# Moving the last two batches' Strassen row sums (`t_sum`) from the GpSimd queue to the Vector engine at the attention/FFN seam

A Trainium2 kernel in raw Bass, reviewed for correctness before it was run.

## The reference

~~~python
import numpy as np
import jax
import jax.numpy as jnp
def _softmax(x, axis=-1):
    return jax.nn.softmax(x, axis=axis)
def _gelu(x):
    return jax.nn.gelu(x, approximate=True)
def _silu(x):
    return jax.nn.silu(x)
def _sigmoid(x):
    return jax.nn.sigmoid(x)
def _layernorm(x, axis=-1, eps=1e-05):
    m = jnp.mean(x, axis=axis, keepdims=True)
    v = jnp.var(x, axis=axis, keepdims=True)
    return (x - m) / jnp.sqrt(v + eps)
def _scatter_add(tgt, idx, src, axis=0):
    return tgt.at[idx].add(src)
def _segment_sum(src, seg, n):
    return jax.ops.segment_sum(src, seg, n)
kernel_name = 'mk_xattn_ffn_d1_seqx_r4_dfd509'
def setup_inputs(seed: int=0):
    np.random.seed(seed)
    _w = jnp.asarray
    def _rec_inputs():
        import jax
        import jax.numpy as jnp
        _rk = jax.random.key(seed)
        x = -7.109e-05 + 0.9999 * jax.random.normal(jax.random.fold_in(_rk, 1), (8, 256, 1024), jnp.float32)
        _lenS = 256 - jax.random.randint(jax.random.fold_in(_rk, 7), (8,), 0, max(1, 256 // 4) + 1, jnp.int32)
        _lenS2 = 256 - jax.random.randint(jax.random.fold_in(_rk, 8), (8,), 0, max(1, 256 // 4) + 1, jnp.int32)
        _ctx_4096P = jax.random.normal(jax.random.fold_in(_rk, 11), (8, 16, 1024), jnp.float32)
        _ctx_4096c = jax.random.dirichlet(jax.random.fold_in(_rk, 511), 0.3 * jnp.ones((16,), jnp.float32), (8, 256))
        _ctx_4096t = jnp.einsum('bsk,bkd->bsd', _ctx_4096c, _ctx_4096P)
        _ctx_4096t = _ctx_4096t * jax.lax.rsqrt(jnp.mean(jnp.square(_ctx_4096t)) + 1e-12) * 0.953939
        ctx_4096 = -2.6191e-05 + 0.999952 * (_ctx_4096t + 0.3 * jax.random.normal(jax.random.fold_in(_rk, 611), (8, 256, 1024), jnp.float32))
        return (x, ctx_4096)
    x, ctx_4096 = _rec_inputs()
    def _L0_xattn_setup():
        import jax, jax.numpy as jnp
        import numpy as np
        TEXT_DIM = 1024
        FEATURE_DIM = 1024
        def _xavier_uniform(key, shape):
            fan_in, fan_out = (shape[1], shape[0])
            limit = float(np.sqrt(6.0 / (fan_in + fan_out)))
            return jax.random.uniform(key, shape, jnp.float32, -limit, limit)
        key = jax.random.key(seed)
        k1, k2, k3, k4 = jax.random.split(key, 4)
        text = jax.random.normal(k1, (8, 512, TEXT_DIM), jnp.float32)
        features = jax.random.normal(k2, (8, 144, FEATURE_DIM), jnp.float32)
        Wq = _xavier_uniform(k3, (FEATURE_DIM, TEXT_DIM))
        bq = jnp.zeros((FEATURE_DIM,), jnp.float32)
        Wk = _xavier_uniform(k4, (FEATURE_DIM, FEATURE_DIM))
        bk = jnp.zeros((FEATURE_DIM,), jnp.float32)
        return {'text': text, 'features': features, 'Wq': Wq, 'bq': bq, 'Wk': Wk, 'bk': bk}
    _L0_xattn_all = _L0_xattn_setup()
    _L0_xattn_in = {k: v for k, v in _L0_xattn_all.items() if k in ('Wq', 'bq', 'Wk', 'bk')}
    del _L0_xattn_all
    def _L0_ffn_setup():
        import jax, jax.numpy as jnp
        import numpy as np
        BLOCK = 64
        NF4_CODE = jnp.array([-1.0, -0.6961928009986877, -0.5250730514526367, -0.39491748809814453, -0.28444138169288635, -0.18477343022823334, -0.09105003625154495, 0.0, 0.07958029955625534, 0.16093020141124725, 0.24611230194568634, 0.33791524171829224, 0.44070982933044434, 0.5626170039176941, 0.7229568362236023, 1.0], dtype=jnp.float32)
        def dequant_nf4(q, absmax, shape):
            w = NF4_CODE[q.reshape(-1)]
            w = w.reshape(-1, BLOCK) * absmax[:, None]
            return w.reshape(shape)
        key = jax.random.key(seed)
        ks = jax.random.split(key, 7)
        HD, M = (1024, 3584)
        nblk = HD * M // BLOCK
        x = jax.random.normal(ks[0], (2, 512, HD), dtype=jnp.float32)
        gate_q = jax.random.randint(ks[1], (M, HD), 0, 16, dtype=jnp.int32)
        up_q = jax.random.randint(ks[2], (M, HD), 0, 16, dtype=jnp.int32)
        down_q = jax.random.randint(ks[3], (HD, M), 0, 16, dtype=jnp.int32)
        gate_absmax = jax.random.uniform(ks[4], (nblk,), dtype=jnp.float32) * 0.05
        up_absmax = jax.random.uniform(ks[5], (nblk,), dtype=jnp.float32) * 0.05
        down_absmax = jax.random.uniform(ks[6], (nblk,), dtype=jnp.float32) * 0.05
        return {'x': x, 'gate_q': gate_q, 'gate_absmax': gate_absmax, 'up_q': up_q, 'up_absmax': up_absmax, 'down_q': down_q, 'down_absmax': down_absmax}
    _L0_ffn_all = _L0_ffn_setup()
    _L0_ffn_in = {k: v for k, v in _L0_ffn_all.items() if k in ('gate_q', 'gate_absmax', 'up_q', 'up_absmax', 'down_q', 'down_absmax')}
    del _L0_ffn_all
    return {'x': x, 'ctx_4096': ctx_4096, 'L0_xattn_Wq': _L0_xattn_in['Wq'], 'L0_xattn_bq': _L0_xattn_in['bq'], 'L0_xattn_Wk': _L0_xattn_in['Wk'], 'L0_xattn_bk': _L0_xattn_in['bk'], 'L0_ffn_gate_q': _L0_ffn_in['gate_q'], 'L0_ffn_gate_absmax': _L0_ffn_in['gate_absmax'], 'L0_ffn_up_q': _L0_ffn_in['up_q'], 'L0_ffn_up_absmax': _L0_ffn_in['up_absmax'], 'L0_ffn_down_q': _L0_ffn_in['down_q'], 'L0_ffn_down_absmax': _L0_ffn_in['down_absmax']}
def reference(x, ctx_4096, L0_xattn_Wq, L0_xattn_bq, L0_xattn_Wk, L0_xattn_bk, L0_ffn_gate_q, L0_ffn_gate_absmax, L0_ffn_up_q, L0_ffn_up_absmax, L0_ffn_down_q, L0_ffn_down_absmax):
    import jax
    import jax.numpy as jnp
    def _L0_xattn_ref(text, features, Wq, bq, Wk, bk):
        import jax, jax.numpy as jnp
        import numpy as np
        TEXT_DIM = 1024
        FEATURE_DIM = 1024
        def _xavier_uniform(key, shape):
            fan_in, fan_out = (shape[1], shape[0])
            limit = float(np.sqrt(6.0 / (fan_in + fan_out)))
            return jax.random.uniform(key, shape, jnp.float32, -limit, limit)
        Q = jnp.einsum('btx,dx->btd', text, Wq) + bq
        K = jnp.einsum('bpx,dx->bpd', features, Wk) + bk
        scale = 1.0 / jnp.sqrt(jnp.asarray(K.shape[-1], K.dtype))
        scores = jnp.einsum('btd,bpd->btp', Q, K) * scale
        attn = jax.nn.softmax(scores, axis=-1)
        attended = jnp.einsum('btp,bpd->btd', attn, features)
        return attended
    def _L0_ffn_ref(x, gate_q, gate_absmax, up_q, up_absmax, down_q, down_absmax):
        import jax, jax.numpy as jnp
        import numpy as np
        BLOCK = 64
        NF4_CODE = jnp.array([-1.0, -0.6961928009986877, -0.5250730514526367, -0.39491748809814453, -0.28444138169288635, -0.18477343022823334, -0.09105003625154495, 0.0, 0.07958029955625534, 0.16093020141124725, 0.24611230194568634, 0.33791524171829224, 0.44070982933044434, 0.5626170039176941, 0.7229568362236023, 1.0], dtype=jnp.float32)
        def dequant_nf4(q, absmax, shape):
            w = NF4_CODE[q.reshape(-1)]
            w = w.reshape(-1, BLOCK) * absmax[:, None]
            return w.reshape(shape)
        HD = x.shape[-1]
        M = gate_q.shape[0]
        Wg = dequant_nf4(gate_q, gate_absmax, (M, HD))
        Wu = dequant_nf4(up_q, up_absmax, (M, HD))
        Wd = dequant_nf4(down_q, down_absmax, (HD, M))
        g = jnp.einsum('bsh,mh->bsm', x, Wg)
        u = jnp.einsum('bsh,mh->bsm', x, Wu)
        h = jax.nn.silu(g) * u
        return jnp.einsum('bsm,hm->bsh', h, Wd)
    x = x + _L0_xattn_ref(_layernorm(x, axis=-1), ctx_4096, L0_xattn_Wq, L0_xattn_bq, L0_xattn_Wk, L0_xattn_bk)
    x = x + _L0_ffn_ref(_layernorm(x, axis=-1), L0_ffn_gate_q, L0_ffn_gate_absmax, L0_ffn_up_q, L0_ffn_up_absmax, L0_ffn_down_q, L0_ffn_down_absmax)
    return x
_drawn_inputs = setup_inputs
def setup_inputs(seed=0):
    import zlib
    import numpy as np
    out = dict(_drawn_inputs(seed))
    spreads = {'L0_xattn_bq': (0.0, 0.423), 'L0_xattn_bk': (0.0, 0.8)}
    factors = {}
    for name, (base, spread) in spreads.items():
        noise = np.random.default_rng([zlib.crc32(name.encode()), seed]).standard_normal(out[name].shape)
        drawn = base * np.exp(spread * noise) if base else spread * noise
        out[name] = jnp.asarray(drawn.astype(out[name].dtype))
    for name, factor in factors.items():
        out[name] = (out[name] * factor).astype(out[name].dtype)
    return out
~~~

## The kernel before

This version passed the check below.

Parts that the change does not touch are left out, as marked.

~~~python
from contextlib import ExitStack
import numpy as np
import concourse.bass as bass
from concourse import mybir
ALU = mybir.AluOpType
ACT = mybir.ActivationFunctionType
AX = mybir.AxisListType
F32 = mybir.dt.float32
F16 = mybir.dt.float16
BF16 = mybir.dt.bfloat16
I32 = mybir.dt.int32
P = 128
BANK = 512
BATCH, SEQ, DIM = 8, 256, 1024
HID = 3584
QBLOCK = 64
TOK = BATCH * SEQ
KT = DIM // P
NT = TOK // P
TB = SEQ // P
CH = HID // P
KB = DIM // QBLOCK
MB = HID // QBLOCK
EPS = 1e-5
SCORE_SCALE = float(DIM) ** -0.5
X_SCALE = 1024.0
W_SCALE = 1024.0
H_BOUND_SCALE = 2.0 ** -7
A_BOUND = 2.0 ** 15
W_BOUND = 2.0 ** 15
R_BOUND = 2.0 ** 15
K_BOUND = 2.0 ** 14
P_SCALE = 1024.0
TINY = 1e-15
RSQRT_SEED = 0x5F3759DF + 0x3FC00000
CUBIC_STEPS = 2
ZERO_CODE = 7.0
FACTORS = [
# ... lines 39 to 44 left out
SQUARES = [(0, 0), (1, 0), (0, 1), (1, 1), (2, 0), (3, 0), (2, 1), (3, 1), (2, 2), (3, 2)]
READY = [max(n for n, (f, _) in enumerate(SQUARES) if f == i) + 1 for i in range(len(FACTORS))]
NF = len(FACTORS)
OPS = len(SQUARES)
STEPS = NF + 1
SQ_RING = 4
Q_RING, HALF_RING, SLOTS = 3, 5, 9
ROW_BANK, COL_BANK = 4, 3
PARTS = ((0, 0), (0, 1), (1, 0))
HALVES = DIM // BANK
PRODUCTS = 7
Y_RING = 4
NBLK = TOK // BANK
PAIRS = BATCH // 2
X2_SCALE = 512.0
T_RING = 4
T_PLACES = ((0, 8, 16, 24, 32, 40, 48), (96, 80, 56, 64, 72, 104, 88))
LATE = tuple((BATCH - 3, j) for j in (3, 5, 4, 6)) + tuple((BATCH - 2, j) for j in (3, 5, 0, 1, 2, 4, 6)) + tuple((BATCH - 1, j) for j in (0, 3, 5, 1, 2, 4, 6))
LATE_BANKS = (0, 1, 0, 1, 5, 1, 5, 1, 5, 1, 5, 1, 5, 7, 0, 7, 0, 7)
STORED = 7 * (BATCH - 3) + 3
LATE_SLOTS = 11
STAGES = CH
PIECES = 7
SPLIT_STEPS = 14
QUADRANTS = ((0, 0), (1, 0), (1, 1), (0, 1))
A11, A21, A22, A12, SUM_1, SUM_2, SUM_3, SUM_4 = range(8)
PIECE_BUF = (A11, SUM_1, SUM_2, A12, SUM_3, SUM_4, A22)
GATE_UP_UNITS = 4 * STAGES
GATE_UP_PIECES = PIECES * STAGES
DOWN_UNITS = HALVES * CH
FIRST_SLOTS = PIECES
SLOT_COUNT = 2 * PIECES * STAGES
CH_PAIRS = CH // 2
H_A11, H_A22, H_S1, H_A12, H_S3, H_S2, H_S4 = range(PRODUCTS)
FORM_HI_AT = {H_A11: 8, H_A22: 10, H_S1: 13, H_A12: 15, H_S3: 17, H_S2: 19, H_S4: 21}
FORM_SUM_AT = (12, 14, 16, 18)
P1, P5, P6, P2, P7, P3, P4 = range(PRODUCTS)
EVICTS = (P2, P7, P3, P4)
GROUP_FORM = (H_A11, H_A12, H_S4, H_S1, H_S2, H_S3, H_A22)
GROUP_QUAD = (0, 1, 2, 3, 3, 0, 1)
GROUP_SUM = (None, None, None, None, 0, 1, 2)
GROUP_OUT = (None, (0, 0), (0, 1), (1, 0), (0, 1), (1, 1), (1, 0))
FRESH_GROUPS, KEPT_GROUPS, ROW_GROUPS, PRE_GROUPS, PART_OF = (0, 2, 3), (2, 3), (1, 4, 5, 6), (4, 5, 6), {4: 2, 6: 3}
SAVED_IN_W = 2
CREDIT, FULL, FORMS_END = (9, 14), (35, 50), 9
DOWN_STEPS = PRODUCTS * CH_PAIRS
DOWN_SQ_RING = 6
ATTEND_PHASES = 10
HIDDEN_PHASE = ATTEND_PHASES * BATCH
DOWN_PHASE = HIDDEN_PHASE + SLOT_COUNT
# ... lines 95 to 111 left out
def other_work(k):
# ... lines 113 to 115 left out
    return dve, act
def wait(eng, sem, count):
    if count > 0:
        eng.wait_ge(sem, count)
def ring_count(n, ring):
    return 16 * (n // ring + 1)
# ... lines 122 to 172 left out
class Units:
    def __init__(self, nc, stack):
        def sb(name, shape, dt):
            return stack.enter_context(nc.sbuf_tensor(name, shape, dt))
        def sem(name):
            return stack.enter_context(nc.semaphore(name))
# ... lines 179 to 209 left out
def turn_piece(nc, sp, un, t, z):
# ... lines 211 to 219 left out
    sp.dma_start(dst, un.halves[:, z % HALF_RING, :, :].rearrange("p a c -> p (a c)"), transpose=True).then_inc(
        un.s_turned[z % HALF_RING], 16)
def turned(eng, un, z):
    eng.wait_ge(un.s_turned[z % HALF_RING], ring_count(z, HALF_RING))
def square_place(un, u, f):
    n = (NF * (u - GATE_UP_UNITS) + f) % DOWN_SQ_RING
# ... lines 226 to 251 left out
def factor(nc, dve, un, t, u, i):
    chunk, mat, half, buf = unit_place(u)
    if i > 0:
# ... lines 255 to 263 left out
        nc.vector.scalar_tensor_tensor(out=out, in0=square_place(un, u, i - 1), scalar=FACTORS[i - 1][1],
                                       in1=un.w[:, buf, :], op0=ALU.add, op1=ALU.mult).then_inc(un.s_fac, 1)
        return
    if mat < 2:
# ... lines 268 to 275 left out
    nc.vector.scalar_tensor_tensor(out=un.w[:, buf, :].rearrange("p (b j) -> p b j", j=QBLOCK),
                                   in0=un.q[:, u % Q_RING, :].rearrange("p (b j) -> p b j", j=QBLOCK), scalar=-ZERO_CODE,
                                   in1=s, op0=ALU.add, op1=ALU.mult).then_inc(un.s_fac, 1)
def difference(nc, dve, un, t, v):
    dve.wait_ge(un.s_fac, STEPS * (GATE_UP_UNITS + v + 1))
    w = un.w[:, v % 4, :]
    nc.vector.tensor_tensor(w, w, t.saved[v - 3 * CH_PAIRS], ALU.subtract).then_inc(un.s_dif, 1)
def unit_done(eng, un, v):
    if v < 3 * CH_PAIRS:
        eng.wait_ge(un.s_fac, STEPS * (GATE_UP_UNITS + v + 1))
    else:
        eng.wait_ge(un.s_dif, v - 3 * CH_PAIRS + 1)
def combine(nc, dve, un, stage, out, left, right, op):
    wait(dve, un.s_wlo, last_piece_in(out, PIECES * stage) + 1)
# ... lines 290 to 306 left out
def piece_lo(nc, dve, un, t, z):
# ... lines 308 to 311 left out
    nc.vector.scalar_tensor_tensor(out=un.halves[:, z % HALF_RING, 1, :], in0=source_of(un, t, z), scalar=1.0,
                                   in1=un.halves[:, z % HALF_RING, 0, :], op0=ALU.mult, op1=ALU.subtract).then_inc(un.s_wlo, 1)
def decode_dve(nc, dve, un, t):
    for stage in range(STAGES):
# ... lines 316 to 521 left out
PLAN = Plan()
SUM_AT = [4 * CH_PAIRS - 4 + n for n in range(3 * CH_PAIRS)]
# ... lines 524 to 532 left out
def xattn_ffn_kernel(nc, x, ctx, Wq, bq, Wk, bk, gate_q, gate_absmax, up_q, up_absmax, down_q, down_absmax, out, ys, xs, hs, yp):
    with ExitStack() as whole:
        def sb(name, shape, dt):
            return whole.enter_context(nc.sbuf_tensor(name, shape, dt))
        def sem(name):
            return whole.enter_context(nc.semaphore(name))
# ... lines 539 to 547 left out
        T = sb("T", [P, 112 * KB_16], F16)
# ... lines 549 to 562 left out
        t.ps = whole.enter_context(nc.psum_tensor("ps", [P, 8, BANK], F32))
# ... lines 564 to 611 left out
        with ExitStack() as attn:
            def sba(name, shape, dt):
                return attn.enter_context(nc.sbuf_tensor(name, shape, dt))
# ... lines 615 to 653 left out
def prepare(nc, t, un):
    with ExitStack() as st:
        def sb(name, shape, dt):
            return st.enter_context(nc.sbuf_tensor(name, shape, dt))
        def sem(name):
            return st.enter_context(nc.semaphore(name))
        ps = t.ps
        BANKS = [COL_BANK, *range(ROW_BANK, ROW_BANK + HALVES)]
        BANKS += [i for i in range(KT) if i not in BANKS]
        XQ = 4
        EARLY_SUMS = 4
        SPLITS_FIRST = 6
        BY_BANK, BIAS_AT = 2, 6
# ... lines 667 to 713 left out
        with nc.Block() as block:
# ... lines 715 to 777 left out
            def _(pool):
                nc.gpsimd.memset(t.ident[:, :], 0.0).then_inc(s_id, 1)
                nc.gpsimd.memset(ones[:, :], 1.0).then_inc(s_id, 1)
                pool.wait_ge(s_id, 2)
                nc.gpsimd.affine_select(out=t.ident[:, :], in_=t.ident[:, :], compare_op=ALU.not_equal, fill=1.0, base=0,
                                        pattern=[[-1, P]], channel_multiplier=1).then_inc(s_id, 1)
                pool.wait_ge(s_top, 1)
                nc.gpsimd.partition_all_reduce(topall[:, 2:5], top[:, 2:5], P, bass.bass_isa.ReduceOp.max).then_inc(s_topall, 1)
                pool.wait_ge(s_top, 2)
                nc.gpsimd.partition_all_reduce(topall[:, 0:2], top[:, 0:2], P, bass.bass_isa.ReduceOp.max).then_inc(s_topall, 1)
                pool.wait_ge(s_kmax, 1)
                nc.gpsimd.partition_all_reduce(t.kall[:, :], t.kmax[:, :], P, bass.bass_isa.ReduceOp.max)
# ... lines 790 to 829 left out
            def _(dve):
# ... lines 831 to 835 left out
                def lo_parts(h, scale):
                    for n, i in enumerate(BANKS):
                        dve.wait_ge(s_ahi, h * KT + n + 1)
                        cols = slice(h * BANK, (h + 1) * BANK)
                        nc.vector.scalar_tensor_tensor(out=t.A[:, 1, i, cols], in0=ps[:, i, :], scalar=scale,
                                                       in1=t.A[:, 0, i, cols], op0=ALU.mult, op1=ALU.subtract).then_inc(s_alo, 1)
                def bias_sums(k):
                    for j, row in enumerate((wq(k), wk(k))):
# ... lines 844 to 846 left out
                        else:
                            link(nc.vector.scalar_tensor_tensor(out=sums[:, j, :], in0=row, scalar=b, in1=sums[:, j, :],
                                                                op0=ALU.mult, op1=ALU.add))
                def unit_scales():
                    dve.wait_ge(s_abs, 48)
# ... lines 852 to 894 left out
                link(nc.vector.tensor_scalar(t.a_out[:, :], topall[:, 2:3], topall[:, 3:4], None, ALU.mult))
                link(nc.vector.tensor_scalar(t.r_out[:, :], topall[:, 2:3], DIM, topall[:, 4:5], ALU.mult, ALU.add))
                link(nc.vector.tensor_scalar(t.r_out[:, :], t.r_out[:, :], topall[:, 3:4], DIM / R_BOUND, ALU.mult, ALU.mult))
                link(nc.vector.reciprocal(t.r_in[:, :], t.r_out[:, :]))
                nc.vector.tensor_scalar(t.a_out[:, :], t.a_out[:, :], t.r_in[:, :], DIM / (A_BOUND * X_SCALE), ALU.mult, ALU.mult)
                for k in range(KT):
                    dve.wait_ge(s_split_hi, k + 1)
                    for j, (wt, split) in enumerate(((wq(k), wq16(k)), (wk(k)[:, BANK:DIM], wk16(k)))):
                        last = nc.vector.scalar_tensor_tensor(out=split[:, 1, :], in0=wt, scalar=w_in[:, j:j + 1], in1=split[:, 0, :],
                                                              op0=ALU.mult, op1=ALU.subtract)
                    last.then_inc(s_split_lo, 1)
                    if k < KT - 1:
# ... lines 907 to 918 left out
                nc.vector.tensor_reduce(t.kmax[:, :], t.keys[:, :, :], axis=AX.XY, op=ALU.max,
                                        apply_absolute_value=True).then_inc(s_kmax, 1)
                dve.wait_ge(s_xdev, NT)
                link(nc.vector.tensor_scalar(t.mv[:, :, 1], xdev[:, :], 1.0 / DIM, None, ALU.mult))
                for _ in rsqrt(nc, t.rstd[:, :], t.mv[:, :, 1], t.guess[:, :], t.var[:, :], X_SCALE, link):
                    pass
                nc.vector.scalar_tensor_tensor(out=t.shift[:, :], in0=t.mv[:, :, 0], scalar=-1.0, in1=t.rstd[:, :], op0=ALU.mult, op1=ALU.mult)
                dve.wait_ge(s_split_used, 5)
                for i in range(TB):
                    nc.vector.tensor_scalar(t.xn[:, i, :], x_tile(i), t.mv[:, i, 0:1], t.rstd[:, i:i + 1], ALU.subtract, ALU.mult)
                lo_parts(1, A_IN_2)
def y_rows(t, b):
    return t.yr[:, b % TB] if b < BATCH - 1 else t.xn
def y_moments(nc, dve, t, b, s_bn):
    for i in range(TB):
        for h in range(HALVES):
            last = nc.vector.bn_stats(t.stats[:, i, h, :], y_rows(t, b)[:, i, h * BANK:(h + 1) * BANK])
    last.then_inc(s_bn, 1)
def y_scales(nc, dve, t, b, link):
    wait(dve, t.s_yn, TB * b)
    for i in range(TB):
        last = nc.vector.bn_aggr(t.mv2[:, i, :], t.stats[:, i, :, :].rearrange("p a b -> p (a b)"))
    link(last)
    for _ in rsqrt(nc, t.rstd2[:, :], t.mv2[:, :, 1], t.guess2[:, :], t.var2[:, :], X2_SCALE, link):
        pass
    nc.vector.scalar_tensor_tensor(out=t.shift2[:, :], in0=t.mv2[:, :, 0], scalar=-1.0, in1=t.rstd2[:, :], op0=ALU.mult,
                                   op1=ALU.mult).then_inc(t.s_yscale, 1)
def y_normalise(nc, act, t, b, i):
    act.wait_ge(t.s_yscale, b + 1)
    wait(act, t.s_tlo, min(PIECES * b, STORED))
    wait(act, t.s_tp, sum(row < b for row, _ in LATE))
    nc.scalar.activation(t.yn[:, i].rearrange("p h d -> p (h d)"), y_rows(t, b)[:, i, :], ACT.Identity,
                         scale=t.rstd2[:, i:i + 1], bias=t.shift2[:, i:i + 1]).then_inc(t.s_yn, 1)
def t_sum(nc, pool, t, b, n):
    pool.wait_ge(t.s_yn, TB * (b + 1))
    B11, B21, B12, B22 = (t.yn[:, i, h, :] for i in range(TB) for h in range(HALVES))
    if n == 0:
        nc.gpsimd.tensor_tensor(t.tb[:, 0, :], B12, B11, ALU.subtract).then_inc(t.s_tadd, 1)
    elif n == 1:
        pool.wait_ge(t.s_tadd, 4 * b + 1)
        nc.gpsimd.tensor_tensor(t.tb[:, 1, :], B22, t.tb[:, 0, :], ALU.subtract).then_inc(t.s_tadd, 1)
    elif n == 2:
        nc.gpsimd.tensor_tensor(B12, B22, B12, ALU.subtract).then_inc(t.s_tadd, 1)
    else:
        pool.wait_ge(t.s_tadd, 4 * b + 2)
        nc.gpsimd.tensor_tensor(t.tb[:, 2, :], B21, t.tb[:, 1, :], ALU.subtract).then_inc(t.s_tadd, 1)
def t_rows(t, j):
    return (t.yn[:, 0, 0, :], t.tb[:, 0, :], t.tb[:, 1, :], t.yn[:, 0, 1, :], t.yn[:, 1, 0, :], t.yn[:, 1, 1, :], t.tb[:, 2, :])[j]
def t_rows_due(eng, t, b, j):
    if j in (0, 3, 5):
        eng.wait_ge(t.s_yn, TB * b + (1 if j < 5 else 2))
    else:
        eng.wait_ge(t.s_tadd, 4 * b + {1: 1, 2: 2, 4: 3, 6: 4}[j])
def t_hi(nc, act, t, b, j):
    n = PIECES * b + j
    t_rows_due(act, t, b, j)
    wait(act, t.s_tt[n % T_RING], 16 * (n // T_RING))
    nc.scalar.copy(t.t16[:, n % T_RING, 0, :], t_rows(t, j)).then_inc(t.s_thi, 1)
def t_lo(nc, dve, t, b, j):
    n = PIECES * b + j
    dve.wait_ge(t.s_thi, n + 1)
    nc.vector.scalar_tensor_tensor(out=t.t16[:, n % T_RING, 1, :], in0=t_rows(t, j), scalar=1.0, in1=t.t16[:, n % T_RING, 0, :],
                                   op0=ALU.mult, op1=ALU.subtract).then_inc(t.s_tlo, 1)
def t_turn(nc, sp, t, b, j):
    n = PIECES * b + j
    sp.wait_ge(t.s_tlo, n + 1)
    wait(sp, t.s_ts[n % T_RING], 16 * (n // T_RING))
    sp.dma_start(t.tst[:, n % T_RING].rearrange("p a k m -> p (a k) m"), t.t16[:, n % T_RING].rearrange("p a d -> p (a d)"), transpose=True).then_inc(t.s_tt[n % T_RING], 16)
def t_turned(eng, t, n):
    eng.wait_ge(t.s_tt[n % T_RING], ring_count(n, T_RING))
def t_store(nc, sp, t, n):
    t_turned(sp, t, n)
    sp.dma_start(t.xs[n % PIECES, :, n // PIECES, :], t.tst[:, n % T_RING].rearrange("p a k m -> p (a k m)")).then_inc(
        t.s_ts[n % T_RING], 16)
def t_stored(eng, t, n):
    eng.wait_ge(t.s_ts[n % T_RING], ring_count(n, T_RING))
def t_load(nc, pool, t, side, j):
    batches = [b for b in range(PAIRS * side, PAIRS * (side + 1)) if (b, j) not in LATE]
    for b in batches:
        t_stored(pool, t, PIECES * b + j)
    nc.gpsimd.dma_start(t.T[side][j][:, 0:len(batches), :], t.xs[j, :, batches[0]:batches[-1] + 1, :]).then_inc(t.s_T[side][j], 16)
def late_turn(nc, pe, t, m):
    b, j = LATE[m]
# ... lines 1002 to 1012 left out
def late_lo(nc, dve, t, m):
    b, j = LATE[m]
    dve.wait_ge(t.s_tph, m + 1)
    nc.vector.tensor_tensor(t.Tp[1][j][:, b - PAIRS, 1], t.ps[:, LATE_BANKS[m], :].rearrange("p (k t) -> p k t", k=4),
                            t.Tp[1][j][:, b - PAIRS, 0], ALU.subtract).then_inc(t.s_tpl, 1)
def attend(nc, t, un, streams, then, st):
    def sb(name, shape, dt):
        return st.enter_context(nc.sbuf_tensor(name, shape, dt))
    def sem(name):
        return st.enter_context(nc.semaphore(name + "_a"))
# ... lines 1023 to 1025 left out
    R_RING, R_BANKS = 4, (2, 3, 6, 7)
# ... lines 1027 to 1041 left out
    XG = TB * HALVES
    ATT = TB * HALVES
    LAST_ATT_BANKS = (6, 7, 3, 6)
    KEYS_HI_AT = (2, 3)
    PROBS_AT = 1
    LAST = BATCH - 1
    BY_DMA = (1, 2)
# ... lines 1049 to 1071 left out
    def sync(sp):
# ... lines 1073 to 1097 left out
        def step(b):
# ... lines 1099 to 1120 left out
            if b >= 2:
                if more:
                    sp.wait_ge(t.s_yn, TB * (c + 1))
                    sp.wait_ge(t.s_store, 16 * (c + 1))
                else:
                    sp.wait_ge(s_t, x_groups(b + 1))
                    sp.wait_ge(s_dot, TB * BATCH)
                sp.dma_start(y_rows(t, b)[:, :, :], t.x_t[:, TB * b:TB * (b + 1), :]).then_inc(s_xr[b % TB], 16)
            units_due(base + 8)
            if b >= 2:
                t_next(c, 2)
            if b > 0:
                store_y(b - 1)
            if b >= 2 and more:
                t_next(c, 3)
            units_due(base + 9)
            if b >= 2 and more:
                t_next(c, 4)
        for u in range(Q_RING):
            load_unit(nc, sp, un, t, u)
        for b in range(BATCH):
            step(b)
        for n in range(STORED - 2, STORED):
            t_store(nc, sp, t, n)
        store_y(LAST)
    def gpsimd(pool):
        def step(b):
            for o in range(KT):
                pool.wait_ge(s_rev, KT * b + o + 1)
                if b == LAST and o == KT - 1:
                    t_load(nc, pool, t, 0, 0)
                nc.gpsimd.tensor_tensor(RT[:, 1, o, :], R32[:, o % R_RING, :], RT[:, 0, o, :], ALU.subtract).then_inc(s_rlo, 1)
                if b >= 2 and o >= 5:
                    t_sum(nc, pool, t, b - 2, o - 5)
            if b >= 2:
                t_sum(nc, pool, t, b - 2, 3)
        for b in range(BATCH):
            step(b)
        t_turned(pool, t, STORED - 1)
        for j in range(1, 5):
            t_load(nc, pool, t, 0, j)
        pool.wait_ge(s_scores, TB * BATCH)
        t_load(nc, pool, t, 0, 5)
        t_load(nc, pool, t, 0, 6)
        pool.wait_ge(s_klo, TB * BATCH)
        pool.wait_ge(t.s_store, 16 * (LAST - 1))
        t_load(nc, pool, t, 1, 3)
        pool.wait_ge(s_xn, TB * LAST)
        t_load(nc, pool, t, 1, 4)
        t_load(nc, pool, t, 1, 5)
        pool.wait_ge(s_att, ATT * LAST)
        t_load(nc, pool, t, 1, 6)
        for n in range(4):
            t_sum(nc, pool, t, LAST - 1, n)
        pool.wait_ge(s_att, ATT * BATCH)
        t_load(nc, pool, t, 1, 0)
        for n in range(STORED - T_RING, STORED):
            t_stored(pool, t, n)
        t_load(nc, pool, t, 1, 1)
        pool.wait_ge(t.s_store, 16 * LAST)
        t_load(nc, pool, t, 1, 2)
        for n in range(4):
            t_sum(nc, pool, t, LAST, n)
    def tensor(pe):
        def turn(bank, src):
            for k in range(4):
                last = nc.tensor.transpose(ps[:, bank, k * P:(k + 1) * P], src[:, k * P:(k + 1) * P], ident[:, :])
            last.then_inc(s_t, 1)
        def turn_probs(b):
            pe.wait_ge(s_probs, TB * (b + 1))
            for k in range(TB):
                for i in range(TB):
                    last = nc.tensor.transpose(ps[:, 4, (k * TB + i) * P:(k * TB + i + 1) * P],
                                               probs[:, i, k * P:(k + 1) * P], ident[:, :])
            last.then_inc(s_pt, 1)
        def spread_max(b):
            pe.wait_ge(s_kdiag, b)
            nc.tensor.matmul(spread_place(), t.ones[:, :], kdiag[:, :], start=True, stop=True).then_inc(s_kspread, 1)
        def attended(b, n):
            if n == 0:
                pe.wait_ge(s_ptlo, b + 1)
                pe.wait_ge(s_klo, TB * (b + 1))
            i, h = n // HALVES, n % HALVES
            if b < LAST:
                pe.wait_ge(s_rev, KT * (b + 1) + KT - ATT + n + 1)
            elif n == ATT - 1:
                pe.wait_ge(s_y, ATT * b + 1)
            todo = [(k, a, c) for k in range(TB) for a, c in PARTS]
            for m, (k, a, c) in enumerate(todo):
                last = nc.tensor.matmul(att_bank(b, n), probsT[:, a, k, i * P:(i + 1) * P],
                                        keys16[:, b % 2, c, k, h * BANK:(h + 1) * BANK],
                                        start=m == 0, stop=m == len(todo) - 1)
            last.then_inc(s_att, 1)
        def turn_x(b, g):
            if b > 0:
                pe.wait_ge(s_xn, TB * (b - 1) + g // HALVES + 1)
# ... lines 1217 to 1424 left out
    def vector(dve):
# ... lines 1426 to 1430 left out
        def bias_dots(b):
            for i in range(TB):
# ... lines 1433 to 1435 left out
                nc.vector.tensor_tensor_reduce(out=dump[:, :], in0=xn[:, i, :], in1=t.key_row[:, :], scale=1.0, scalar=0.0,
                                               op0=ALU.mult, op1=ALU.add,
                                               accum_out=dots[:, b % 2, i:i + 1]).then_inc(s_dot, 1)
        def x_lo(b, g):
            hi, lo = x_group(b, g)[1]
            dve.wait_ge(s_xhi, x_groups(b) + g + 1)
            nc.vector.tensor_tensor(lo, ps[:, x_bank(b, g), :].rearrange("p (k t) -> p k t", k=4), hi,
                                    ALU.subtract).then_inc(s_xlo, 1)
        def rows_lo(b, i):
            dve.wait_ge(s_x16hi, TB * BY_DMA.index(b) + i + 1)
            nc.vector.scalar_tensor_tensor(out=t.xn16[:, 1, i, :], in0=xn[:, i, :], scalar=1.0, in1=t.xn16[:, 0, i, :],
                                           op0=ALU.mult, op1=ALU.subtract).then_inc(s_x16lo, 1)
        def key_max(b):
            dve.wait_ge(s_keys, 16 * b)
# ... lines 1450 to 1462 left out
        def keys_lo(b, i):
            dve.wait_ge(s_khi, TB * b + i + 1)
            nc.vector.scalar_tensor_tensor(out=keys16[:, b % 2, 1, i, :], in0=keys[:, i, :], scalar=k_in[:, 0:1],
                                           in1=keys16[:, b % 2, 0, i, :], op0=ALU.mult, op1=ALU.subtract).then_inc(s_klo, 1)
        def probs_lo(b):
            dve.wait_ge(s_ptev, b + 1)
            nc.vector.scalar_tensor_tensor(out=probsT[:, 1, :, :].rearrange("p k t -> p (k t)"), in0=ps[:, 4, :], scalar=P_SCALE,
                                           in1=probsT[:, 0, :, :].rearrange("p k t -> p (k t)"),
                                           op0=ALU.mult, op1=ALU.subtract).then_inc(s_ptlo, 1)
        def score_rows(b):
            dve.wait_ge(s_dot, TB * (b + 1))
            dve.wait_ge(s_neg, TB * b)
            link(nc.vector.tensor_scalar(row[:, :], dots[:, b % 2, :], 1.0 / X_SCALE, t.bias_dot[:, 0:1], ALU.mult, ALU.add))
            link(nc.vector.tensor_scalar(row_scaled[:, :], row[:, :], SCORE_SCALE, None, ALU.mult))
        def shift_of(b, i):
# ... lines 1478 to 1480 left out
            link(nc.vector.scalar_tensor_tensor(out=top[:, i:i + 1], in0=mx[:, i:i + 1], scalar=score_out[:, parity:parity + 1],
                                                in1=row[:, i:i + 1], op0=ALU.mult, op1=ALU.add))
            nc.vector.scalar_tensor_tensor(out=neg[:, i:i + 1], in0=top[:, i:i + 1], scalar=-SCORE_SCALE,
                                           in1=row_scaled[:, i:i + 1], op0=ALU.mult, op1=ALU.add).then_inc(s_neg, 1)
        def row_sums(b):
            parity = b % 2
# ... lines 1487 to 1490 left out
        def residual(b, n):
# ... lines 1492 to 1496 left out
            nc.vector.scalar_tensor_tensor(out=tile, in0=att_bank(b, n), scalar=rsum[:, b % 2, i:i + 1],
                                           in1=tile, op0=ALU.mult, op1=ALU.add).then_inc(s_y, 1)
        def moments(b):
            dve.wait_ge(s_y, ATT * (b + 1))
# ... lines 1501 to 1550 left out
                    x_lo(b + 1, 3)
                key_max(b + 1)
            else:
                late_lo(nc, dve, t, 2)
            streams.dve.run(base + 8)
            score_rows(b)
            dve.wait_ge(s_out, b + 1)
            shift_of(b, 0)
            if old and more:
                t_lo(nc, dve, t, c, 3)
            if b == LAST:
                late_lo(nc, dve, t, 3)
            shift_of(b, 1)
            if old and more:
                t_lo(nc, dve, t, c, 4)
            if b == 0:
                bias_dots(1)
            if b > 0:
                moments(b - 1)
            row_sums(b)
            streams.dve.run(base + 9)
        for g in range(XG):
            x_lo(0, g)
        nc.vector.tensor_scalar(t.query_col[:, :], ps[:, COL_BANK, 0:KT], t.r_in[:, :], None, ALU.mult)
        nc.vector.tensor_copy(t.bias_dot[:, :], ps[:, COL_BANK, KT:KT + 1])
        nc.vector.tensor_copy(t.key_row[:, :].rearrange("p (h n) -> p h n", h=HALVES),
                              ps[:, ROW_BANK:ROW_BANK + HALVES, :]).then_inc(s_bias, 1)
        for b in range(BATCH):
            step(b)
        probs_lo(LAST)
        scales(LAST - 1)
        for n in range(ATT):
            residual(LAST, n)
        late_lo(nc, dve, t, 4)
        late_lo(nc, dve, t, 5)
        moments(LAST)
        late_lo(nc, dve, t, 6)
        late_lo(nc, dve, t, 7)
        scales(LAST)
        then.combined(dve, 2)
        for m in range(8, 11):
            late_lo(nc, dve, t, m)
        then.combined(dve, 4)
        streams.dve.run(HIDDEN_PHASE + 5)
        late_lo(nc, dve, t, 11)
        late_lo(nc, dve, t, 12)
        streams.dve.run(HIDDEN_PHASE + 6)
        late_lo(nc, dve, t, 13)
        for m in range(14, 18):
            late_lo(nc, dve, t, m)
            then.combined(dve, m - 8)
            streams.dve.run(HIDDEN_PHASE + m - 7)
    parts = Shared()
    parts.sync, parts.gpsimd, parts.tensor, parts.scalar, parts.vector = sync, gpsimd, tensor, scalar, vector
    return parts
def feed_forward(nc, t, un, streams, st):
    def sem(name):
        return st.enter_context(nc.semaphore(name + "_f"))
    ps, s_mm = t.ps, t.s_mm
    X, Y, Z, V = 0, 2, 4, 6
    EVICT_BANK = {P2: X, P7: V, P3: Z, P4: Y}
    EVICT_PLACE = {P2: (0, 0), P7: (1, 1), P3: (0, 1), P4: (1, 0)}
    HST_RING, H_RING = 4, len(t.h_in)
    EARLY_H = 4
    Q_AHEAD, ROWS_AT, Y_AT = 3, 1, 3
    BANKS = 8
    FORM_BUF = {H_A11: 0, H_A22: 1, H_S1: 1, H_A12: 3, H_S3: 2, H_S2: 0, H_S4: 3}
    SUM_FORMS = (H_S1, H_S3, H_S2, H_S4)
    LAST_IN_BUF = (H_S2, H_S2, H_S3, H_S4)
    FORMS = PRODUCTS * CH
    W_TMP = 4
    LAST = BATCH - 1
    s_hst = [sem(f"s_hst{i}") for i in range(HST_RING)]
    s_hl = [sem(f"s_hl{i}") for i in range(H_RING)]
    s_yl = [sem(f"s_yl{i}") for i in range(2)]
    s_st = [sem(f"s_st{i}") for i in range(2)]
    s_xy, s_p5, s_z, s_v, s_silu, s_h, s_hsum, s_hhi, s_hlo, s_hd, s_dn, s_yev = (
# ... lines 1628 to 1630 left out
    def evicted(stage, product, side):
        n = EVICTS.index(product)
        return 8 * (stage // 2) + (4 * side + n if stage == 0 else 2 * n + side) + 1
    def freed(eng, stage, product, side):
        if stage >= 0:
            eng.wait_ge(s_h if stage % 2 else s_silu, evicted(stage, product, side))
    def form_number(pair, form, side):
        return 2 * (PRODUCTS * pair + form) + side
# ... lines 1639 to 1647 left out
    def out_place(group, j):
        row, half = GROUP_OUT[group]
        return TB * j + row, slice(half * BANK, (half + 1) * BANK)
    def y_landed(eng, group):
        n = ROW_GROUPS.index(group)
        eng.wait_ge(s_yl[n % 2], 16 * BANKS * (n // 2 + 1))
    def rows_stored(eng, group):
        eng.wait_ge(s_st[group % 2], 16 * BANKS * ((group + 1) // 2))
    def part_landed(eng, group):
        eng.wait_ge(s_part, 16 * BANKS * (1 if group == 4 else 2))
    def sync(sp):
        def turns_due(phase):
# ... lines 1660 to 1703 left out
        for i in range(2):
            sp.wait_ge(s_st[i], 16 * BANKS * 3)
    def gpsimd(pool):
        def loads_due(phase):
            for u in PLAN.loads.get(phase, ()):
                if u >= PLAN.early_loads:
                    load_unit(nc, pool, un, t, u)
        def stores_due(k):
            for pair, form, side in forms_at(k, 2):
                n = form_number(pair, form, side)
                pool.wait_ge(s_hlo, n + 1)
                nc.gpsimd.dma_start(t.hs[form, pair, :, side, :], t.hst[:, n % HST_RING].rearrange("p a d -> p (a d)")).then_inc(s_hst[n % HST_RING], 16)
        def load_h(m):
            if m < DOWN_STEPS:
# ... lines 1718 to 1721 left out
                for side in range(2):
                    n = form_number(pair, form, side)
                    pool.wait_ge(s_hst[n % HST_RING], ring_count(n, HST_RING))
                nc.gpsimd.dma_start(t.h_in[m % H_RING].rearrange("p n a d -> p n (a d)"), t.hs[form, pair]).then_inc(s_hl[m % H_RING], 16)
        for k in range(SLOT_COUNT):
            stores_due(k)
# ... lines 1728 to 1850 left out
    def combined(dve, k):
        stage, product, side = product_at(k)
        pair = stage // 2
        if product == P6:
            dve.wait_ge(s_mm, k + 1)
            dve.wait_ge(s_p5, 2 * stage + side + 1)
            nc.vector.tensor_tensor(ps[:, Z + side, :], ps[:, Y + side, :], t.p5[:, side, :], ALU.add).then_inc(s_z, 1)
        if product == P7:
            dve.wait_ge(s_mm, k + 1)
            freed(dve, stage - 1, P7, side)
            nc.vector.tensor_tensor(ps[:, V + side, :], ps[:, Y + side, :], t.p5[:, side, :], ALU.add).then_inc(s_v, 1)
        if stage % 2 and product in EVICTS:
            row, _ = EVICT_PLACE[product]
# ... lines 1864 to 1873 left out
    def vector(dve):
        def forms_sum(k):
            for pair, i, side in sums_in(k):
                a11, a22, a21, a12 = (t.act_buf[2 * n + side] for n in range(4))
                before = 8 * pair + 2 * i + side - 1
                if i == 0:
                    dve.wait_ge(s_h, 8 * pair + 5 + side)
                    dve.wait_ge(s_hlo, form_number(pair, H_A22, side) + 1)
                    nc.vector.tensor_tensor(a22, a21, a22, ALU.add).then_inc(s_hsum, 1)
                elif i == 1:
                    dve.wait_ge(s_hsum, before)
                    nc.vector.tensor_tensor(a21, a11, a21, ALU.subtract).then_inc(s_hsum, 1)
                elif i == 2:
                    dve.wait_ge(s_hsum, before)
                    dve.wait_ge(s_hlo, form_number(pair, H_A11, side) + 1)
                    nc.vector.tensor_tensor(a11, a22, a11, ALU.subtract).then_inc(s_hsum, 1)
                else:
                    dve.wait_ge(s_hsum, before)
                    dve.wait_ge(s_hlo, form_number(pair, H_A12, side) + 1)
                    nc.vector.tensor_tensor(a12, a12, a11, ALU.subtract).then_inc(s_hsum, 1)
        def forms_lo(k):
            for pair, form, side in forms_at(k, 1):
                n = form_number(pair, form, side)
                dve.wait_ge(s_hhi, n + 1)
                nc.vector.scalar_tensor_tensor(out=t.hst[:, n % HST_RING, 1, :], in0=t.act_buf[2 * FORM_BUF[form] + side], scalar=1.0,
                                               in1=t.hst[:, n % HST_RING, 0, :], op0=ALU.mult, op1=ALU.subtract).then_inc(s_hlo, 1)
        def sum_of(n):
            which, pair = n // CH_PAIRS, n % CH_PAIRS
# ... lines 1902 to 1909 left out
            wait(dve, s_wsumlo, n - 1)
            nc.vector.tensor_tensor(tmp, left[:, 0], right[:, 0], ALU.subtract).then_inc(s_wdif, 1)
            dve.wait_ge(s_wdif, 2 * n + 1)
            nc.vector.tensor_tensor(tmp, tmp, left[:, 1], ALU.add).then_inc(s_wdif, 1)
            dve.wait_ge(s_wdif, 2 * n + 2)
            nc.vector.tensor_tensor(tmp, tmp, right[:, 1], ALU.subtract).then_inc(s_wsum, 1)
            used = (3 * CH_PAIRS + pair, pair, CH_PAIRS + pair)[which]
            dve.wait_ge(*down_freed(used))
            dve.wait_ge(s_wsum, n + 1)
            nc.vector.tensor_copy(place[:, 0], tmp).then_inc(s_wsumhi, 1)
            dve.wait_ge(s_wsumhi, n + 1)
            nc.vector.tensor_tensor(place[:, 1], tmp, place[:, 0], ALU.subtract).then_inc(s_wsumlo, 1)
        def ahead(group, j):
            y_landed(dve, group)
# ... lines 1924 to 1929 left out
            nc.vector.scalar_tensor_tensor(out=t.y_out_rows[j], in0=rest, scalar=t.y_out[:, 0:1], in1=t.y_out_rows[j],
                                           op0=ALU.mult, op1=ALU.add).then_inc(s_pre, 1)
        def keep_first(j):
            if j == 0:
# ... lines 1934 to 1936 left out
        def keep_part(group, j):
# ... lines 1938 to 1940 left out
            nc.vector.scalar_tensor_tensor(out=t.y_out_rows[j], in0=ps[:, j, :], scalar=1.0 if group == 2 else -1.0, in1=t.first[j],
                                           op0=ALU.mult, op1=ALU.add).then_inc(s_yev, 1)
        def add_down(group, j):
            if group in PRE_GROUPS:
# ... lines 1945 to 1948 left out
            nc.vector.scalar_tensor_tensor(out=t.y_out_rows[j], in0=ps[:, j, :], scalar=t.y_out[:, 0:1], in1=t.y_out_rows[j],
                                           op0=ALU.mult, op1=ALU.add).then_inc(s_yev, 1)
        for k in range(LATE_SLOTS, SLOT_COUNT):
            combined(dve, k - 1)
# ... lines 1953 to 1981 left out
_INS = ["x", "ctx_4096", "L0_xattn_Wq", "L0_xattn_bq", "L0_xattn_Wk", "L0_xattn_bk", "L0_ffn_gate_q",
        "L0_ffn_gate_absmax", "L0_ffn_up_q", "L0_ffn_up_absmax", "L0_ffn_down_q", "L0_ffn_down_absmax"]
def kernel(**inputs):
# ... lines 1985 to 1988 left out
    for name in _INS:
        a = np.ascontiguousarray(inputs[name])
        arrays[f"in_{name}"] = a
        args.append(nc.dram_tensor(f"in_{name}", a.shape, mybir.dt.from_np(a.dtype), kind="ExternalInput").ap())
    args.append(nc.dram_tensor("out_0", (BATCH, SEQ, DIM), F32, kind="ExternalOutput").ap())
    args.append(nc.dram_tensor("keep_y", (P, NT, DIM), F32).ap())
    args.append(nc.dram_tensor("keep_x", (PIECES, P, BATCH, 2 * BANK), F16).ap())
    args.append(nc.dram_tensor("keep_h", (PRODUCTS, CH_PAIRS, P, 2, 2 * BANK), F16).ap())
    args.append(nc.dram_tensor("keep_p", (len(KEPT_GROUPS), P, NT // 2, BANK), F32).ap())
# ... lines 1998 to 2001 left out
~~~

## The change

The sums that form the activation pieces for batches 6 and 7 sit on the critical path into the late transposes. On GpSimd they run slowly and queue behind the `t_load` DMAs. The change gives `t_sum` the engine and the add builder as arguments, keeps batches 0 to 5 on GpSimd, and issues the last two batches' sums from the Vector engine between the `late_lo` steps. A wait for `s_tadd` at 24 hands the semaphore over from one engine to the other.

~~~diff
--- before.py
+++ after.py
@@ -948,21 +948,21 @@
     wait(act, t.s_tlo, min(PIECES * b, STORED))
     wait(act, t.s_tp, sum(row < b for row, _ in LATE))
     nc.scalar.activation(t.yn[:, i].rearrange("p h d -> p (h d)"), y_rows(t, b)[:, i, :], ACT.Identity,
                          scale=t.rstd2[:, i:i + 1], bias=t.shift2[:, i:i + 1]).then_inc(t.s_yn, 1)
-def t_sum(nc, pool, t, b, n):
-    pool.wait_ge(t.s_yn, TB * (b + 1))
+def t_sum(eng, add, t, b, n):
+    eng.wait_ge(t.s_yn, TB * (b + 1))
     B11, B21, B12, B22 = (t.yn[:, i, h, :] for i in range(TB) for h in range(HALVES))
     if n == 0:
-        nc.gpsimd.tensor_tensor(t.tb[:, 0, :], B12, B11, ALU.subtract).then_inc(t.s_tadd, 1)
+        add(t.tb[:, 0, :], B12, B11, ALU.subtract).then_inc(t.s_tadd, 1)
     elif n == 1:
-        pool.wait_ge(t.s_tadd, 4 * b + 1)
-        nc.gpsimd.tensor_tensor(t.tb[:, 1, :], B22, t.tb[:, 0, :], ALU.subtract).then_inc(t.s_tadd, 1)
+        eng.wait_ge(t.s_tadd, 4 * b + 1)
+        add(t.tb[:, 1, :], B22, t.tb[:, 0, :], ALU.subtract).then_inc(t.s_tadd, 1)
     elif n == 2:
-        nc.gpsimd.tensor_tensor(B12, B22, B12, ALU.subtract).then_inc(t.s_tadd, 1)
+        add(B12, B22, B12, ALU.subtract).then_inc(t.s_tadd, 1)
     else:
-        pool.wait_ge(t.s_tadd, 4 * b + 2)
-        nc.gpsimd.tensor_tensor(t.tb[:, 2, :], B21, t.tb[:, 1, :], ALU.subtract).then_inc(t.s_tadd, 1)
+        eng.wait_ge(t.s_tadd, 4 * b + 2)
+        add(t.tb[:, 2, :], B21, t.tb[:, 1, :], ALU.subtract).then_inc(t.s_tadd, 1)
 def t_rows(t, j):
     return (t.yn[:, 0, 0, :], t.tb[:, 0, :], t.tb[:, 1, :], t.yn[:, 0, 1, :], t.yn[:, 1, 0, :], t.yn[:, 1, 1, :], t.tb[:, 2, :])[j]
 def t_rows_due(eng, t, b, j):
     if j in (0, 3, 5):
@@ -1150,11 +1150,11 @@
                 if b == LAST and o == KT - 1:
                     t_load(nc, pool, t, 0, 0)
                 nc.gpsimd.tensor_tensor(RT[:, 1, o, :], R32[:, o % R_RING, :], RT[:, 0, o, :], ALU.subtract).then_inc(s_rlo, 1)
                 if b >= 2 and o >= 5:
-                    t_sum(nc, pool, t, b - 2, o - 5)
+                    t_sum(pool, nc.gpsimd.tensor_tensor, t, b - 2, o - 5)
             if b >= 2:
-                t_sum(nc, pool, t, b - 2, 3)
+                t_sum(pool, nc.gpsimd.tensor_tensor, t, b - 2, 3)
         for b in range(BATCH):
             step(b)
         t_turned(pool, t, STORED - 1)
         for j in range(1, 5):
@@ -1169,19 +1169,15 @@
         t_load(nc, pool, t, 1, 4)
         t_load(nc, pool, t, 1, 5)
         pool.wait_ge(s_att, ATT * LAST)
         t_load(nc, pool, t, 1, 6)
-        for n in range(4):
-            t_sum(nc, pool, t, LAST - 1, n)
         pool.wait_ge(s_att, ATT * BATCH)
         t_load(nc, pool, t, 1, 0)
         for n in range(STORED - T_RING, STORED):
             t_stored(pool, t, n)
         t_load(nc, pool, t, 1, 1)
         pool.wait_ge(t.s_store, 16 * LAST)
         t_load(nc, pool, t, 1, 2)
-        for n in range(4):
-            t_sum(nc, pool, t, LAST, n)
     def tensor(pe):
         def turn(bank, src):
             for k in range(4):
                 last = nc.tensor.transpose(ps[:, bank, k * P:(k + 1) * P], src[:, k * P:(k + 1) * P], ident[:, :])
@@ -1580,18 +1576,25 @@
         probs_lo(LAST)
         scales(LAST - 1)
         for n in range(ATT):
             residual(LAST, n)
+        dve.wait_ge(t.s_tadd, 4 * (LAST - 1))
+        t_sum(dve, nc.vector.tensor_tensor, t, LAST - 1, 0)
         late_lo(nc, dve, t, 4)
+        t_sum(dve, nc.vector.tensor_tensor, t, LAST - 1, 1)
         late_lo(nc, dve, t, 5)
+        t_sum(dve, nc.vector.tensor_tensor, t, LAST - 1, 2)
+        t_sum(dve, nc.vector.tensor_tensor, t, LAST - 1, 3)
         moments(LAST)
         late_lo(nc, dve, t, 6)
         late_lo(nc, dve, t, 7)
         scales(LAST)
         then.combined(dve, 2)
         for m in range(8, 11):
             late_lo(nc, dve, t, m)
         then.combined(dve, 4)
+        for n in range(4):
+            t_sum(dve, nc.vector.tensor_tensor, t, LAST, n)
         streams.dve.run(HIDDEN_PHASE + 5)
         late_lo(nc, dve, t, 11)
         late_lo(nc, dve, t, 12)
         streams.dve.run(HIDDEN_PHASE + 6)
~~~

## The check

The check is the build for the chip, then a run in the instruction-level simulator with its race detector on. The run must end, and the outputs must be finite and agree with the reference within bounds. The ways it can end:

A. it passes
B. a data race: two accesses to the same memory (SBUF, PSUM or DRAM) that nothing orders, a PSUM bank conflict among them
C. a semaphore race: a wait that different increments can meet, or an increment or clear that is not ordered with a wait and can change what the wait sees
D. deadlock or hang: instructions wait on each other for ever, whether the build finds the cycle, the simulator stops, or the run times out
E. NaN or inf turns up in an output or on the way
F. wrong values: finite, but they differ from the reference by more than the check allows
G. a read of memory that was never written or still holds another tile's data, or an access out of bounds
H. the build refuses the kernel: no space, an operand or instruction that the hardware rules do not allow, or a check of the builder such as low-precision accumulation
I. the chip stops the program with an error

## The review, before the run

**`s_tadd` counts: safe.** GpSimd issues `t_sum` for `b - 2` with b = 2..7, so batches 0..5 give 24 increments. The Vector engine first runs `dve.wait_ge(t.s_tadd, 4 * (LAST - 1))`, which is 24, then adds 25..28 for batch 6 and 29..32 for batch 7. Waits in `t_rows_due` up to 24 are met by GpSimd alone, and later ones by the Vector engine alone.

**`t_sum` on the Vector engine: safe.**
- n = 1 waits for 4b+1 before reading `tb[0]`, and n = 3 waits for 4b+2 before reading `tb[1]`.
- n = 2 overwrites B12 in place after n = 0 has completed.
- Reuse of `tb` and `yn` is covered by `s_yn >= TB * (b + 1)`. `y_normalise` waits for the earlier batches' `s_tlo` and `s_tp`.
- Operands are fp32 in SBUF with the same shapes as before, so the numerics hold.

**Deadlock, batch 6.** `t_sum(6, 0)` needs `s_yn >= 14`. That needs `s_yscale >= 7`, which `scales(LAST - 1)` supplies earlier on this queue. It also needs 38 `s_tlo` and 4 `s_tp`. Late turn 5 needs both normalised rows anyway, and turns 4 and 5 use banks 5 and 1. This closes.

**Deadlock, batch 7.** `t_sum(7, 0)` needs `s_yn >= 16`, hence `s_tp >= 11`. `late_lo` 8..10 and `scales(LAST)` come earlier on the Vector queue. It now blocks `streams.dve.run(HIDDEN_PHASE + 5)`. It would hang only if ScalarE runs dependent stream work before `y_normalise(7, 1)`. That order is not shown, so some doubt stays.

**What the GpSimd queue lost.** The removed calls were also waits. `t_sum(..., LAST - 1, n)` made GpSimd wait for `s_yn >= 14` before the loads of T[1][0], T[1][1] and T[1][2]. GpSimd's last remaining `s_yn` wait is 12, from batch 5.

**T[1][2] against `yr[0]`.** A T tile is 4 × 1024 fp16, or 8 KB. `T_PLACES` puts T[1][2] at 56 and T[1][3] at 64. `y_rows` uses two slots of `yr`, each of 2 × 1024 fp32, 8 KB. The waits show the overlay:
- T[1][3] waits for `s_store >= 16 * (LAST - 1)`, the store of batch 5, which lives in `yr[1]`.
- T[1][2] waits for `s_store >= 16 * LAST`, the store of batch 6, which lives in `yr[0]`.

So the T[1][2] load lands on `yr[0]`. With batches 6 and 7 in LATE it copies batches 4 and 5, which is 4 KB or row tile 0.

`yr[0]` has another reader: ScalarE's `y_normalise(6, 0)` reads `y_rows(t, b)[:, i, :]`. The sync queue shows that freeing a `yr` slot takes two waits, `t.s_yn, TB * (c + 1)` and `t.s_store, 16 * (c + 1)`. For T[1][2] the first half came only from the removed `t_sum`.

**Whether another wait covers that read.**
- `s_store >= 112` says the DMA store of batch 6 has read the rows. It says nothing about ScalarE.
- `s_att >= 32` reaches `attended(7, 3)`, which waits for `s_y >= 29`, i.e. `residual(7, 0)`. That follows `scales(6)`, so the Vector engine's moment reads are covered. `y_normalise(6)` only starts after `scales(6)` and is not in the chain.
- `t_stored` for 34..37 concerns pieces of batches 4 and 5, all before `y_normalise(6)`.
- Only a late turn of batch 6 ahead of `attended(7, 3)` on TensorE would close it. The Vector order, four residuals and then `late_lo` 4, argues against that.

The DMA write into `yr[0]` and the ScalarE read are therefore unordered. In time the read probably finishes first, so values would likely survive, but an ordering-based detector should report the pair.

**Second effect, same class.** `s_tadd >= 29` used to carry GpSimd's `t_stored` and `s_store >= 112` waits to the late pieces of batch 7 that write T[1][1] and T[1][2]. It no longer does, and the unshown `late_turn` code may or may not wait itself.

**Least trusted place:** `pool.wait_ge(t.s_store, 16 * LAST)` followed by `t_load(nc, pool, t, 1, 2)`, with no `s_yn` wait above 12 left before it.

A 0.19, B 0.67, C 0.03, D 0.07, E 0.01, F 0.01, G 0.01, H 0.01, I 0.00

Forecast: B

## The result

The version failed with a data race.

~~~text
RaceCondition: Single-core race (core 0)
WRITE(T) without proper synchronization with prior op READ(T) which is Activation instruction #414, but this WRITE is only synchronized with Activation instructions through #412. The current op is SDMA packets on SWDGE queue 0 (qPoolDynamic) engines 0,1,2,3,4,5,6,7,8,9,10,11,12,13,14,15 (#13 on engine 0).
Prior Instruction I-14766 : ACT Activation wait:S[s_tp]>=4 out=[dt.float32@tail_set+2048:[[11264, 128], [1, 1024]]] in=[dt.float32@T_set+14336:[[28672, 128], [1, 1024]], dt.float32@shift2_set:[[2, 128], [1, 1]], dt.float32@rstd2_set:[[2, 128], [1, 1]], 0] func=ActivationFunctionType.Identity  update:S[s_yn]++1
Current Instruction I-2329 :  PL DMACopy wait:S[s_ts1]>=160 out=[dt.float16@T_set+28672:[[57344, 128], [1, 2048]]] in=[dt.float16@keep_x_set+2101248:[[8192, 128], [1, 2048]]] queue=qPoolDynamic mode=Copy oob_is_err=True cce_op=AluOpType.bypass single_packet=False ant_dge_precooked=False  update:S[s_T1_2]+=16
~~~

## The repair

A later version passed the same check. Against the failing version:

~~~diff
--- before.py
+++ after.py
@@ -1170,18 +1170,19 @@
         t_load(nc, pool, t, 1, 5)
         pool.wait_ge(s_att, ATT * LAST)
         t_load(nc, pool, t, 1, 6)
         pool.wait_ge(s_att, ATT * BATCH)
         t_load(nc, pool, t, 1, 0)
         for n in range(STORED - T_RING, STORED):
             t_stored(pool, t, n)
         t_load(nc, pool, t, 1, 1)
         pool.wait_ge(t.s_store, 16 * LAST)
+        pool.wait_ge(t.s_yn, TB * LAST)
         t_load(nc, pool, t, 1, 2)
     def tensor(pe):
         def turn(bank, src):
             for k in range(4):
                 last = nc.tensor.transpose(ps[:, bank, k * P:(k + 1) * P], src[:, k * P:(k + 1) * P], ident[:, :])
             last.then_inc(s_t, 1)
         def turn_probs(b):
             pe.wait_ge(s_probs, TB * (b + 1))
             for k in range(TB):
~~~

## Why

**The fault.** The diff removes four GpSimd `t_sum` calls for batch `LAST - 1`. Each began with `pool.wait_ge(t.s_yn, TB * (b + 1))`, which is 14 for b = 6. Every later load on that queue inherited this wait, and `t_load(nc, pool, t, 1, 2)` needed it. The moved calls carry the same wait on the Vector queue, where it does not hold GpSimd back. The removed batch 7 calls stood after this load, so they never ordered it.

**The write in the message.**
- `T_set+28672` in fp16 elements is byte 57344, or 56 KB, which is the place `T_PLACES[1][2]`.
- Batches 6 and 7 of piece 2 are in `LATE`, so the load copies batches 4 and 5: 2 × 1024 fp16, the printed `[1, 2048]`, or 4 KB.
- The source offset 2101248 is 2 × 1048576 + 4 × 1024: piece 2, starting at batch 4.
- The wait `s_ts1 >= 160` is `t_stored` for n = 7 × 5 + 2 = 37: 37 % 4 = 1 and 16 × (9 + 1) = 160. So this is `t_load(1, 2)`.

**The read in the message.**
- `T_set+14336` in fp32 elements is again byte 57344, and 1024 fp32 is the same 4 KB.
- `s_tp >= 4` counts the `LATE` entries with a row below 6, so b = 6.
- The scale and bias sit at offset 0, so i = 0. This is `y_normalise(6, 0)` reading row tile 0 of `yr[0]`.

**Why nothing orders them.**
- The last `s_yn` wait left on GpSimd ahead of this load is in `t_sum` for batch 5, at 12. `y_normalise(6, 0)` makes the 13th increment.
- `pool.wait_ge(t.s_store, 16 * LAST)` waits for the store of batch 6. That is another reader of the rows, on a DMA queue.
- `pool.wait_ge(s_att, ATT * BATCH)` reaches back, through `pe.wait_ge(s_y, ATT * b + 1)`, to `residual(7, 0)` and so past `scales(LAST - 1)` on the Vector queue. `y_normalise(6, 0)` waits for those scales; it does not precede them in the chain.

The detector says the same: the DMA is ordered after Activation instructions through #412, and the read is #414.

**The repair.** Its single added line is `pool.wait_ge(t.s_yn, TB * LAST)`, a wait for 14, placed directly before the load. ScalarE makes two increments per batch, so 14 means that both normalisations of batch 6 have completed. `y_normalise(6, 0)` and `y_normalise(6, 1)` are the 13th and 14th.

This is a real cure. GpSimd does not issue the DMA until the reader has finished, and the threshold is the one the removed calls supplied. The wait can stand after the loads of pieces 0 and 1, because those go to 96 and 80 KB, outside the 8 KB of `yr[0]`, which the printed read places at 56 KB.

**What has nothing to do with it.** The new signature of `t_sum`, the handover `dve.wait_ge(t.s_tadd, 4 * (LAST - 1))`, and the placing of the moved sums on the Vector queue all stand unchanged in the version that passed.

**Not settled.** The evidence does not say what Activation #412 is, which wait gave that bound, or whether the failing version's values would have differed. No output comparison is shown for it. The lines that place `yr` inside `T` are left out; the printed offsets are what establish the overlap.

## On a chip

A chip could be harmed: the architecture page of the Trainium skill calls unsynchronised concurrent access to the same memory a real hazard, and in the code nothing holds the DMA behind the ScalarE read. If the load landed first, row tile 0 of batch 6 would be normalised from fp16 piece data, giving wrong values with nothing in the code to signal it. How often the timing would allow this is not shown.

## The review in hindsight

The review was right in cause and letter. The deciding step was to ask what the old queue lost: "The removed calls were also waits." It then put T[1][2] on `yr[0]` from `T_PLACES` and the two `s_store` waits. The sync queue's pair of waits for reusing a `yr` slot, `s_yn` as well as `s_store`, showed that a second reader existed. The `s_store`, `s_att` and `t_stored` waits before the load were then followed back and judged not to reach `y_normalise(6, 0)`; one path, a late turn ahead of `attended(7, 3)` on TensorE, was held unlikely but not excluded. The tool's offsets, the `s_tp >= 4` wait and the zero scale offset match the named pair exactly.

Two side remarks are weaker. The "Second effect" on `s_tadd >= 29` was left open. The repaired version passed with nothing added for it, so the detector reported no race there on that run. The remark that "values would likely survive" rests on no timing shown.

## What to carry to other kernels

When work moves from one queue to another, its waits move too. For each instruction that stays behind, list the waits it inherited from the moved calls and check whether it still needs one. Where a load reuses another buffer's space, name every reader of the old contents and find a completed wait for each: here the store's semaphore covered the DMA reader but not the ScalarE reader.
